# A change to a kernel

A Trainium2 kernel in raw Bass. Each change is traced through the code before it is run; then its result is given, and at the end why.

## The inputs

From the reference program:

~~~python
kernel_name = 'mk_adj_preln_d2_adj_512_1dd73d'
~~~

The reference program's inputs, by name, type and shape:

~~~text
x: float32 [128, 128, 512]
adj: float32 [128, 128, 128]
L0_gnn_W: float32 [8, 512, 64]
L0_gnn_b: float32 [8, 64]
L0_gnn_a_self: float32 [8, 64]
L0_gnn_a_neigh: float32 [8, 64]
L1_gnn_W1: float32 [1024, 512]
L1_gnn_b1: float32 [1024]
L1_gnn_gamma: float32 [1024]
L1_gnn_beta: float32 [1024]
L1_gnn_W2: float32 [512, 1024]
L1_gnn_b2: float32 [512]
~~~

## The kernel

This version passes the check below. Parts that the changes do not touch are left out, as marked.

~~~python
import concourse.bass as bass
from concourse import mybir
from contextlib import ExitStack
F32 = mybir.dt.float32
F32R = mybir.dt.float32r
ALU = mybir.AluOpType
ACT = mybir.ActivationFunctionType
X = mybir.AxisListType.X
P = 128
AHEAD = 5
UNROLL = 4
EPS = 1e-5
SLOPE = 0.2
ABSENT = -float(2 ** 36)
TINY = 1e-30
class Graph:
    def __init__(self, base, loop=None):
        self.base, self.loop = base, loop
    def plus(self, n):
        return Graph(self.base + n, self.loop)
    def within(self, total):
        return self.loop is not None or 0 <= self.base < total
    def slot(self, ring):
        return self.base % ring
    def has(self, back):
        return self.loop is not None or self.base >= back
    def count(self, back=0, per=1):
        n = (self.base + 1 - back) * per
        return n if self.loop is None else self.loop * (UNROLL * per) + n
    def uses(self, ring, per):
        n = (self.base // ring + 1) * per
        return n if self.loop is None else self.loop * (UNROLL // ring * per) + n
def turns(eng, turn, total, before={}):
    loops = (total - AHEAD - 3) // UNROLL
    for t in range(-AHEAD, 2):
        if t in before:
            before[t]()
        turn(Graph(t))
    with eng.Fori(0, loops) as k:
        for u in range(2, UNROLL + 2):
            turn(Graph(u, k))
    for t in range(2 + loops * UNROLL, total + 2):
        turn(Graph(t))
def gnn_two_layers(nc, x, xT, adj2, W0T, W0U, b0, a_diag, W1T, b1, gammaT, betaT, W2T, b2, out):
    NG, N, D = x.shape
    HEADS = b0.shape[0]
    UN = D // HEADS
    DH = W1T.shape[1]
    DC, HC = D // P, DH // P
    HALF = 512
    HH = HEADS // 2
    CB = HC // 2
    UE = UN + 1
    D2 = D // 2
    EW = 2 * HEADS
    SELF = HEADS + 2
    ROWS = HEADS + 1
    ctx = ExitStack()
    with ctx:
        def sb(name, shape, dt=F32):
            return ctx.enter_context(nc.sbuf_tensor(name, shape, dt))
        def sem(name):
            return ctx.enter_context(nc.semaphore(name))
# ... lines 64 to 66 left out
        raw = sb("raw", [P, 4, 4 * HALF])
        ident = sb("ident", [P, P])
# ... lines 69 to 75 left out
        b2_bc = sb("b2_bc", [P, D])
        t_bc = sb("t_bc", [P, D])
        gamma_beta = sb("gamma_beta", [P, 2, HC])
        x_in = sb("x_in", [P, 4, D])
        adj_in = sb("adj_in", [P, 4, 2, N])
        inc = sb("inc", [P, 2, 2, N])
        mask = sb("mask", [P, N])
# ... lines 83 to 86 left out
        G = sb("G", [P, 4, N + 2])
        G_hi, G_lo = sb("G_hi", [P, N], F32R), sb("G_lo", [P, N], F32R)
        st0 = sb("st0", [P, 6])
# ... lines 90 to 92 left out
        dev = raw[:, 3, DH:2 * DH]
# ... lines 94 to 97 left out
        xT_in = sb("xT_in", [P, 2, DC, N])
        xc = sb("xc", [P, DC, N])
        h0 = sb("h0", [P, DC, 2, N], F32R)
        feats = sb("feats", [P, 2, HEADS, UE])
        e_blk = sb("e_blk", [P, 32])
        mv0 = e_blk[:, HEADS:SELF]
        eT = sb("eT", [P, 32])
# ... lines 105 to 108 left out
        att = sb("att", [P, HEADS, N])
        att_low = sb("att_low", [P, HEADS, N])
        neg_max = sb("neg_max", [P, HEADS])
        attT = sb("attT", [P, HEADS, N])
        rden = sb("rden", [P, HEADS])
        x1 = sb("x1", [P, 2, D])
# ... lines 115 to 124 left out
        def bank(name, n=1):
            return ctx.enter_context(nc.psum_tensor(name, [P, n * HALF], F32))
        p_w1a = bank("p_w1a")
        p_w1b = bank("p_w1b")
        p_att = bank("p_att", 2)
# ... lines 130 to 133 left out
        o_sc = p_ta[:, :]
        p_G = p_tb[:, 0:N + 1]
        p_o = p_att[:, :].rearrange("p (b c) -> p b c", b=2)[:, :, 0:HH * UE].rearrange("p b (h u) -> p b h u", u=UE)
        s_in = [sem(f"s_in{i}") for i in range(4)]
        s_xT = [sem(f"s_xT{i}") for i in range(2)]
        s_out = [sem(f"s_out{i}") for i in range(2)]
        s_vectors, s_small = sem("s_vectors"), sem("s_small")
        s_raw = [sem(f"s_raw{i}") for i in range(5)]
# ... lines 142 to 144 left out
        k_hi, k_lo0, k_lo1, k_lo2 = sem("k_hi"), sem("k_lo0"), sem("k_lo1"), sem("k_lo2")
        k_sums, k_sums_sb, k_mean, k_mean_sb, k_cent = sem("k_sums"), sem("k_sums_sb"), sem("k_mean"), sem("k_mean_sb"), sem("k_cent")
        s_stats0, s_mv0, s_ve0, s_rs0, s_xc = (sem("s_" + n) for n in ("stats0", "mv0", "ve0", "rs0", "xc"))
        s_h0_hi, s_h0_lo, s_feats, s_feats_sb = (sem("s_" + n) for n in ("h0_hi", "h0_lo", "feats", "feats_sb"))
        s_e_blk, s_es_low, s_eT, s_en_out, s_en_bc, s_u = (sem("s_" + n) for n in ("e_blk", "es_low", "eT", "en_out", "en_bc", "u"))
        s_mask, s_max, s_neg_s, s_neg_m, s_shifts, s_att = (sem("s_" + n) for n in ("mask", "max", "neg_s", "neg_m", "shifts", "att"))
        s_exp, s_attT, s_attT_sb, s_o, s_rden, s_osc, s_x1 = (sem("s_" + n) for n in ("exp", "attT", "attT_sb", "o", "rden", "osc", "x1"))
        s_inc, s_sizes, s_row, s_cnt1, s_inv0, s_inv, s_beT, s_G, s_G_sb = (sem("s_" + n) for n in ("inc", "sizes", "row", "cnt1", "inv0", "inv", "beT", "G", "G_sb"))
        s_stats1, s_mv1, s_ve1, s_rs1, s_nm1, s_G_rs, s_h, s_hs, s_xh, s_rest = (sem("s_" + n) for n in ("stats1", "mv1", "ve1", "rs1", "nm1", "G_rs", "h", "hs", "xh", "rest"))
        s_hg, s_hg_hi, s_hg_lo, s_w1, s_pre, s_r = (sem("s_" + n) for n in ("hg", "hg_hi", "hg_lo", "w1", "pre", "r"))
        s_nm2a, s_nm2, s_sq2, s_ve2, s_rs2, s_rB, s_rB_out, s_rT, s_rT_hi, s_rT_lo = (sem("s_" + n) for n in ("nm2a", "nm2", "sq2", "ve2", "rs2", "rB", "rB_out", "rT", "rT_hi", "rT_lo"))
        s_w2, s_z, s_z_hi, s_z_lo, s_y, s_y_sb = (sem("s_" + n) for n in ("w2", "z", "z_hi", "z_lo", "y", "y_sb"))
        s_G_hi, s_G_lo = sem("s_G_hi"), sem("s_G_lo")
        en_rows = nc.dram_tensor("en_rows", [ROWS, N], F32, kind="Internal").ap()
        r_blocks = nc.dram_tensor("r_blocks", [P, DH], F32, kind="Internal").ap()
        block = ctx.enter_context(nc.Block())
        W0v, W1v, W2v = (w.rearrange("(c p) n -> p c n", p=P) for w in (W0T, W1T, W2T))
        PIECES = [
            (W0v, W0_hi[:, :, :, 0:D2], W0_lo[:, :, :, 0:D2]),
# ... lines 164 to 168 left out
        def piece(n):
            return raw[:, n % 4, :].rearrange("p (c n) -> p c n", c=4)
        def as_laid(n):
            return piece(n) if n else raw[:, 0, :].rearrange("p (c b n) -> p c b n", c=4, b=2)
        SMALL = 5
# ... lines 174 to 178 left out
        def _(sp):
            def nth(g):
                return g.base if g.loop is None else g.loop * UNROLL + g.base
            def load_x(g):
                sp.dma_start(x_in[:, g.slot(4), :], x[bass.ds(nth(g), 1), :, :].rearrange("a p d -> p (a d)")).then_inc(s_in[g.slot(4)], 16)
            def load_adj(g):
                if g.has(4):
                    sp.wait_ge(s_inc, g.count(4))
                    sp.wait_ge(s_mask, g.count(4))
                    sp.wait_ge(s_row, g.count(4))
                sp.dma_start(adj_in[:, g.slot(4), :, :], adj2[bass.ds(nth(g), 1), :, :, :].rearrange("a p t n -> p (a t) n")).then_inc(s_in[g.slot(4)], 16)
            def load(g):
                load_x(g)
                load_adj(g)
            def load_xT(g):
                if g.has(2):
                    sp.wait_ge(s_xc, g.count(2))
                sp.dma_start(xT_in[:, g.slot(2), :, :],
                             xT[bass.ds(nth(g), 1), :, :, :].rearrange("a p c n -> p (a c) n")).then_inc(s_xT[g.slot(2)], 16)
            def load_last_piece():
                sp.wait_ge(k_hi, 1)
                sp.wait_ge(k_lo0, 1)
                sp.dma_start(piece(4), PIECES[4][0]).then_inc(s_raw[4], 16)
            def bc(v, n):
                return v.rearrange("(a n) -> a n", a=1).broadcast_to([P, n])
            load(Graph(0))
            load_xT(Graph(0))
            sp.dma_start(a_sb[:, :, :, :], a_diag).then_inc(s_vectors, 16)
            load(Graph(1))
            def turn(t):
                g = t.plus(4)
                if g.within(NG) and (g.loop is not None or g.base >= 2):
                    load_xT(g)
                if t.plus(5).within(NG) and (t.loop is not None or t.base >= -1):
                    load_adj(t.plus(5))
                if g.within(NG + 2):
                    sp.wait_ge(s_eT, g.count())
                    for q in range(4):
                        sp.dma_start(en_rows[:, 32 * q:32 * (q + 1)], eT[32 * q:32 * q + ROWS, :]).then_inc(s_en_out, 16)
                    sp.wait_ge(s_en_out, g.count(per=64))
                    sp.dma_start(u[:, g.slot(2), :, :].rearrange("p h n -> p (h n)"),
                                 en_rows.rearrange("(a h) n -> a (h n)", a=1).broadcast_to([P, ROWS * N])).then_inc(s_en_bc, 16)
                g = t.plus(-2)
                if g.within(NG):
                    sp.wait_ge(s_y_sb, g.count())
                    sp.dma_start(out[bass.ds(nth(g), 1), :, :].rearrange("a p d -> p (a d)"), y[:, g.slot(2), :]).then_inc(s_out[g.slot(2)], 16)
                g = t
                if g.within(NG):
                    sp.wait_ge(s_rB, g.count())
                    sp.dma_start(r_blocks[:, :], rB).then_inc(s_rB_out, 16)
                    sp.wait_ge(s_rB_out, g.count(per=16))
                    for c in range(4):
                        sp.dma_start(rT[32 * c:32 * (c + 1), :].rearrange("a (k q b) -> a k q b", q=4, b=32),
                                     r_blocks.rearrange("(q a) (k c b) -> c a k q b", q=4, c=4, b=32)[c]).then_inc(s_rT, 16)
            def setup_rest():
                load_xT(Graph(1))
                sp.dma_start(b0_bc[:, :], bc(b0.rearrange("h u -> (h u)"), D)).then_inc(s_small, 16)
                sp.dma_start(gamma_beta[:, 0, :], gammaT).then_inc(s_small, 16)
                sp.dma_start(gamma_beta[:, 1, :], betaT).then_inc(s_small, 16)
                load(Graph(2))
                load(Graph(3))
                sp.dma_start(b1_bc[:, :], bc(b1, DH)).then_inc(s_small, 16)
                sp.dma_start(b2_bc[:, :], bc(b2, D)).then_inc(s_small, 16)
                load_last_piece()
            turns(sp, turn, NG, {-3: setup_rest})
            for i in range(2):
                sp.wait_ge(s_out[i], 16 * (NG // 2))
        @block.gpsimd
        def _(pool):
# ... lines 248 to 258 left out
            def rstd(g, mv, ve, rs, s_mv, s_ve, s_rs):
                pool.wait_ge(s_mv, g.count())
                nc.gpsimd.tensor_tensor(ve[:, :], mv[:, 1:2], eps[:, :], ALU.add).then_inc(s_ve, 1)
                pool.wait_ge(s_ve, g.count())
                nc.gpsimd.tensor_tensor(rs, ve[:, :], halfpow[:, :], ALU.pow).then_inc(s_rs, 1)
            def turn(t):
                g = t.plus(2)
                if g.within(NG):
                    pool.wait_ge(s_mask, g.count())
                    pool.wait_ge(s_en_bc, g.plus(2).count(per=16))
                    nc.gpsimd.tensor_tensor(u[:, g.slot(2), 0:HEADS, :], u[:, g.slot(2), 0:HEADS, :],
                                            mask[:, :].unsqueeze(1).broadcast_to([P, HEADS, N]), ALU.add).then_inc(s_u, 1)
                g = t.plus(4)
                if g.within(NG):
                    pool.wait_ge(s_xT[g.slot(2)], g.uses(2, 16))
                    pool.wait_ge(s_en_bc, g.count(per=16))
# ... lines 275 to 280 left out
                if g.within(NG):
                    if g.has(2):
                        pool.wait_ge(s_z, g.count(2))
                    pool.wait_ge(s_ve2, g.count())
                    nc.gpsimd.tensor_tensor(rs2[:, g.slot(2):g.slot(2) + 1], ve2[:, :], halfpow[:, :], ALU.pow).then_inc(s_rs2, 1)
                    s, s4 = g.slot(2), g.slot(4)
                    if g.plus(2).within(NG):
                        pool.wait_ge(s_shifts, g.plus(2).count())
                    pool.wait_ge(s_hs, g.count())
                    pool.wait_ge(s_x1, g.count())
                    nc.gpsimd.tensor_tensor(rest[s4], x1[:, s, :], rest[s4], ALU.add).then_inc(s_xh, 1)
# ... lines 292 to 316 left out
                                            ALU.subtract).then_inc(s_G_lo, 1)
                    pool.wait_ge(s_z_hi, g.count())
                    nc.gpsimd.tensor_tensor(z_lo[:, :], z[:, :], z_hi[:, :], ALU.subtract).then_inc(s_z_lo, 1)
                g = t.plus(5)
                if g.within(NG):
                    if g.has(1):
                        pool.wait_ge(s_rs0, g.count(1))
# ... lines 324 to 329 left out
        def _(act):
            def rounded(n):
                act.wait_ge(s_raw[n], 16)
                if n >= 3:
                    act.wait_ge(k_cent, n - 2)
                nc.scalar.activation(PIECES[n][1], as_laid(n), ACT.Copy).then_inc(k_hi, 1)
            def copy_sums():
                act.wait_ge(k_sums, 1)
                nc.scalar.activation(sums_sb[0:2, :], p_w1a[0:2, :], ACT.Copy).then_inc(k_sums_sb, 1)
            def copy_means():
                act.wait_ge(k_mean, 2)
                act.wait_ge(k_lo1, 2)
                nc.scalar.activation(mean_sb, p_w1a[:, :], ACT.Copy, scale=1.0 / DH).then_inc(k_mean_sb, 1)
                nc.scalar.activation(t_bc[:, :], p_tb[:, :], ACT.Copy).then_inc(k_mean_sb, 1)
# ... lines 344 to 350 left out
            def exps(g, half):
                act.wait_ge(s_shifts, g.count())
                if g.has(1):
                    act.wait_ge(s_attT, g.count(1))
                    act.wait_ge(s_att, g.count(1, per=2))
                for i in range(half * HH, (half + 1) * HH):
                    nc.scalar.activation(att[:, i, :], u[:, g.slot(2), i, :], ACT.Exp, bias=shifts[:, 0, i:i + 1])
                    last = nc.scalar.activation(att_low[:, i, :], u[:, g.slot(2), i, :], ACT.Exp, bias=shifts[:, 1, i:i + 1],
                                                scale=SLOPE)
                last.then_inc(s_exp, 1)
            def turn(t):
                if t.plus(1).within(NG):
                    exps(t.plus(1), 1)
                g = t.plus(3)
                if g.within(NG):
                    act.wait_ge(s_xc, g.count())
                    if g.has(1):
# ... lines 368 to 376 left out
                    if g.has(1):
                        act.wait_ge(s_nm2, g.count(1))
                    nc.scalar.activation(nm2a[:, :], sum2[:, 0:1], ACT.Copy, scale=-1.0 / DH).then_inc(s_nm2a, 1)
                g = t.plus(2)
                if g.within(NG):
                    act.wait_ge(s_in[g.slot(4)], g.uses(4, 32))
                    if g.has(1):
                        act.wait_ge(s_u, g.count(1))
                    nc.scalar.activation(mask[:, :], adj_in[:, g.slot(4), 0, :], ACT.Identity, bias=absent[:, :],
                                         scale=-ABSENT).then_inc(s_mask, 1)
                g = t
                if g.within(NG):
                    act.wait_ge(s_pre, g.count(per=2))
                    nc.scalar.activation(r[:, HALF:DH], r[:, HALF:DH], ACT.Relu, accum_out=sum2[:, 1:2]).then_inc(s_r, 1)
                g = t.plus(1)
                if g.within(NG):
                    act.wait_ge(s_attT, g.count())
                    if g.has(1):
                        act.wait_ge(s_o, g.count(1))
                    nc.scalar.activation(attT[:, :, :].rearrange("p h n -> p (h n)"), p_att[:, :],
                                         ACT.Copy).then_inc(s_attT_sb, 1)
                if t.base == -1:
                    copy_sums()
                if t.base == -1:
                    copy_means()
                g = t
                if g.within(NG):
# ... lines 404 to 410 left out
                    act.wait_ge(s_nm2, g.count())
                    if g.has(1):
                        act.wait_ge(s_ve2, g.count(1))
                    nc.scalar.activation(dev, r, ACT.Square, bias=nm2[:, :], accum_out=sq2[:, :]).then_inc(s_sq2, 1)
                g = t.plus(-1)
                if g.within(NG):
                    if g.has(1):
# ... lines 418 to 427 left out
                    act.wait_ge(s_rs1, g.count())
                    act.wait_ge(s_h, g.count())
                    nc.scalar.activation(rest[g.slot(4)], h[:, g.slot(2), :], ACT.Copy, scale=rs1[:, :]).then_inc(s_hs, 1)
                if t.plus(2).within(NG):
                    exps(t.plus(2), 0)
                g = t.plus(5)
                if g.within(NG) and (g.loop is not None or g.base >= 4):
                    act.wait_ge(s_x1, g.count(4))
                    n = g.base if g.loop is None else g.loop * UNROLL + g.base
                    act.dma_start(x_in[:, g.slot(4), :], x[bass.ds(n, 1), :, :].rearrange("a p d -> p (a d)")).then_inc(s_in[g.slot(4)], 16)
                g = t.plus(1)
                if g.within(NG):
                    act.wait_ge(s_nm1, g.count())
# ... lines 441 to 470 left out
            def setup_w1a():
                rounded(1)
            def setup_w1b():
                rounded(2)
            def setup_w2b():
                rounded(4)
            turns(act, turn, NG, {-2: setup_w1a, -1: setup_w1b, 0: setup_w2b})
        @block.vector
        def _(dve):
            nc.vector.memset(e_blk[:, :], 0.0).then_inc(k_e_pad, 1)
            dve.wait_ge(k_e_pad, 1)
            def rest_of(n, lo):
                dve.wait_ge(k_hi, n + 1)
                nc.vector.tensor_tensor(PIECES[n][2], as_laid(n), PIECES[n][1], ALU.subtract).then_inc(lo, 1)
            def setup_w0():
                rest_of(0, k_lo0)
                dve.wait_ge(k_wa, 1)
                nc.vector.tensor_copy(W0_hi[:, :, 0, D2:D2 + EW], wa_ps).then_inc(k_wa_hi, 1)
                dve.wait_ge(k_wa_hi, 1)
                nc.vector.tensor_tensor(W0_lo[:, :, 0, D2:D2 + EW], wa_ps, W0_hi[:, :, 0, D2:D2 + EW], ALU.subtract).then_inc(k_wa_lo, 1)
            def centre(m):
                for c in range(CB):
                    last = nc.vector.scalar_tensor_tensor(
                        piece(3 + m)[:, c, :], piece(3 + m)[:, c, :], gamma_beta[:, 0, m * CB + c:m * CB + c + 1],
                        mean_sb, ALU.mult, ALU.subtract)
                last.then_inc(k_cent, 1)
            def larger(g, half):
                dve.wait_ge(s_exp, g.count(per=2) - 1 + half)
                heads = slice(half * HH, (half + 1) * HH)
                nc.vector.tensor_tensor(att[:, heads, :], att[:, heads, :], att_low[:, heads, :], ALU.max).then_inc(s_att, 1)
            def feats_of(g, b, scale):
                nc.vector.scalar_tensor_tensor(feats[:, g.slot(2), b * HH:(b + 1) * HH, 0:UN],
                                               (p_fa, p_fb)[b][:, 0:D2].rearrange("p (h u) -> p h u", u=UN), scale,
                                               b0_bc[:, b * D2:(b + 1) * D2].rearrange("p (h u) -> p h u", u=UN),
                                               ALU.mult, ALU.add).then_inc(s_feats_sb, 1)
            def turn(t):
                g = t.plus(2)
                if g.within(NG):
                    dve.wait_ge(s_feats, g.count())
                    if g.base == 0:
# ... lines 511 to 518 left out
                                            ALU.mult).then_inc(s_e_blk, 1)
                    nc.vector.tensor_scalar(e_blk[:, SELF + HEADS:SELF + EW], p_fa[:, D2 + HEADS:D2 + EW], scale, SLOPE,
                                            ALU.mult, ALU.mult).then_inc(s_es_low, 1)
                    if g.has(2):
                        dve.wait_ge(s_o, g.count(2))
                    feats_of(g, 0, scale)
                m = t.plus(4)
                if m.within(NG + 2):
                    if g.within(NG):
                        dve.wait_ge(s_e_blk, g.count())
# ... lines 529 to 549 left out
                        dve.wait_ge(s_rB, g.count(1))
                    nc.vector.scalar_tensor_tensor(r[:, 0:HALF], p_w1a[:, :], inv[:, g.slot(4), 0:1],
                                                   b1_bc[:, 0:HALF], ALU.mult, ALU.add).then_inc(s_pre, 1)
                if t.plus(1).within(NG):
                    larger(t.plus(1), 1)
                g = t.plus(3)
                if g.within(NG):
                    dve.wait_ge(s_h0_hi, g.count())
                    nc.vector.scalar_tensor_tensor(h0[:, :, 1, :], xc[:, :, :], 0.0, h0[:, :, 0, :],
                                                   ALU.max, ALU.subtract).then_inc(s_h0_lo, 1)
                g = t.plus(2)
                if g.within(NG):
                    dve.wait_ge(s_in[g.slot(4)], g.uses(4, 32))
                    if g.has(2):
                        dve.wait_ge(s_G, g.count(2))
                        dve.wait_ge(s_beT, g.count(2))
# ... lines 566 to 605 left out
                    rest_of(1, k_lo1)
                g = t.plus(2)
                if g.within(NG):
                    dve.wait_ge(s_u, g.count())
                    nc.vector.reduce_max(neg_max[:, :], u[:, g.slot(2), 0:HEADS, :], X, negate=True).then_inc(s_max, 1)
                    dve.wait_ge(s_max, g.count())
                    nc.vector.tensor_tensor(neg_s[:, :], neg_max[:, :], e_blk[:, SELF:SELF + HEADS], ALU.subtract).then_inc(s_neg_s, 1)
# ... lines 613 to 630 left out
                if g.within(NG):
                    dve.wait_ge(s_osc, g.count())
                    if g.has(2):
                        dve.wait_ge(s_xh, g.count(2))
                    nc.vector.scalar_tensor_tensor(x1[:, s, :], o_sc, 0.0, x_in[:, g.slot(4), :],
                                                   ALU.max, ALU.add).then_inc(s_x1, 1)
                    dve.wait_ge(s_x1, g.count())
                    nc.vector.bn_stats(st1[:, :], x1[:, s, :]).then_inc(s_stats1, 1)
# ... lines 639 to 662 left out
                    dve.wait_ge(k_mean_sb, 2)
                    centre(0)
                    centre(1)
                if t.plus(2).within(NG):
                    larger(t.plus(2), 0)
                g = t.plus(-1)
                if g.within(NG):
                    dve.wait_ge(s_w2, g.count())
                    dve.wait_ge(s_rs2, g.count())
                    if g.has(1):
                        dve.wait_ge(s_z_lo, g.count(1))
                    nc.vector.scalar_tensor_tensor(z[:, :], p_w1a[:, :], rs2[:, g.slot(2):g.slot(2) + 1], t_bc[:, :],
                                                   ALU.mult, ALU.add).then_inc(s_z, 1)
                g = t.plus(5)
                if g.within(NG):
                    dve.wait_ge(s_in[g.slot(4)], g.uses(4, 32))
                    nc.vector.bn_stats(st0[:, :], x_in[:, g.slot(4), :]).then_inc(s_stats0, 1)
                    dve.wait_ge(s_stats0, g.count())
                    if g.has(1):
                        dve.wait_ge(s_ve0, g.count(1))
# ... lines 683 to 685 left out
                    nc.vector.tensor_tensor(hg_lo[:, :], p_w1b[:, :], hg_hi[:, :], ALU.subtract).then_inc(s_hg_lo, 1)
                if g.within(NG):
                    nc.vector.bn_aggr(mv0, st0[:, :]).then_inc(s_mv0, 1)
            turns(dve, turn, NG, {-3: setup_w0})
        @block.tensor
        def _(pe):
            mm = nc.tensor.matmul
# ... lines 693 to 700 left out
            def sums():
                pe.wait_ge(s_raw[3], 16)
                pe.wait_ge(s_raw[4], 16)
                pe.wait_ge(s_small, SMALL * 16)
                for c in range(HC):
                    last = mm(p_w1a[0:2, :], gamma_beta[:, :, c],
                              piece(3 + c // CB)[:, c % CB, :], start=c == 0, stop=c == HC - 1)
                last.then_inc(k_sums, 1)
            def spread():
                pe.wait_ge(k_sums_sb, 1)
                for row, dst in ((0, p_w1a), (1, p_tb)):
                    mm(dst[:, :], ident[0:2, row:row + 1].broadcast_to([2, P]), sums_sb[0:2, :],
                       start=True, stop=True).then_inc(k_mean, 1)
            def three(dst, hi, lo, w_hi, w_lo, first, final):
                mm(dst, hi, w_hi, start=first, stop=False)
                mm(dst, hi, w_lo, start=False, stop=False)
                return mm(dst, lo, w_hi, start=False, stop=final)
            def high(dst, hi, w_hi, w_lo, first):
                mm(dst, hi, w_hi, start=first, stop=False)
                mm(dst, hi, w_lo, start=False, stop=False)
            def low(dst, lo, w_hi, final):
                return mm(dst, lo, w_hi, start=False, stop=final)
            def part(c):
                return slice(c * P, (c + 1) * P)
            def hidden(g, half, dst):
                n = slice(half * HALF, (half + 1) * HALF)
                for c in range(DC):
                    high(dst[:, :], hg_hi[:, part(c)], W1_hi[:, c, n], W1_lo[:, c, n], c == 0)
                pe.wait_ge(s_hg_lo, g.count())
                for c in range(DC):
                    last = low(dst[:, :], hg_lo[:, part(c)], W1_hi[:, c, n], c == DC - 1)
                last.then_inc(s_w1, 1)
            def features(c, b):
                dst, n = ((p_fa, D2 + EW), (p_fb, D2))[b]
                return three(dst[:, 0:n], h0[:, c, 0, :], h0[:, c, 1, :], W0_hi[:, c, b, 0:n], W0_lo[:, c, b, 0:n], c == 0, c == DC - 1)
            def transposes(dst, src, s):
                for c in range(HALF // P):
                    last = nc.tensor.transpose(dst[:, c * P:(c + 1) * P], src[:, c * P:(c + 1) * P], ident[:, :])
                last.then_inc(s, 1)
            def turn(t):
# ... lines 741 to 752 left out
                        pe.wait_ge(s_G_sb, g.plus(3).count())
                    three(p_tb[:, :], G_hi[:, :], G_lo[:, :], z_hi[:, :], z_lo[:, :],
                          True, True).then_inc(s_y, 1)
                g = t.plus(1)
                if g.within(NG):
                    pe.wait_ge(s_att, g.count(per=2))
                    if g.has(1):
                        pe.wait_ge(s_osc, g.count(1))
                    for i in range(HEADS):
                        last = nc.tensor.transpose(p_att[:, i * N:(i + 1) * N], att[:, i, :], ident[:, :])
                    last.then_inc(s_attT, 1)
                g = t.plus(3)
                if g.within(NG):
                    pe.wait_ge(s_h0_lo, g.count())
                    if g.base == 0:
# ... lines 768 to 773 left out
                        features(c, 1)
                g = t.plus(1)
                if g.within(NG):
                    pe.wait_ge(s_attT_sb, g.count())
                    pe.wait_ge(s_feats_sb, g.count(per=2))
                    for i in range(HEADS):
                        last = mm(p_o[:, i // HH, i % HH, :], attT[:, i, :], feats[:, g.slot(2), i, :], start=True, stop=True)
                    last.then_inc(s_o, 1)
                if t.base == -1:
                    pe.wait_ge(s_G_sb, 1)
# ... lines 784 to 794 left out
                    for c in range(HC):
                        last = low(p_w1a[:, :], rT_lo[:, part(c)], W2_hi[:, c, :], c == HC - 1)
                    last.then_inc(s_w2, 1)
                g = t.plus(3)
                if g.within(NG):
                    features(2, 0)
                g = t.plus(1)
# ... lines 802 to 807 left out
                        last = mm(p_w1b[:, c * P:(c + 1) * P], h[:, g.slot(2), c * P:(c + 1) * P], G_rs[:, :],
                                  start=True, stop=True)
                    last.then_inc(s_hg, 1)
                g = t.plus(3)
                if g.within(NG):
                    features(2, 1)
                    features(3, 0)
# ... lines 815 to 826 left out
            def setup_w1():
                pe.wait_ge(k_lo1, 2)
                pe.wait_ge(k_mean_sb, 2)
            turns(pe, turn, NG, {-1: sums, 0: setup_w1})
_INS = ["x", "xT", "adj2", "W0T", "W0U", "b0", "a_diag", "W1T", "b1", "gammaT", "betaT", "W2T", "b2"]
def kernel(x, adj, L0_gnn_W, L0_gnn_b, L0_gnn_a_self, L0_gnn_a_neigh, L1_gnn_W1, L1_gnn_b1, L1_gnn_gamma,
# ... lines 833 to 855 left out
    for name in _INS:
        a = np.ascontiguousarray(laid[name])
        arrays[f"in_{name}"] = a
        args.append(nc.dram_tensor(f"in_{name}", a.shape, mybir.dt.from_np(a.dtype), kind="ExternalInput").ap())
    out = nc.dram_tensor("out", arrays["in_x"].shape, F32, kind="ExternalOutput").ap()
# ... lines 861 to 864 left out
~~~

## The check

Each version is built for the chip and then run in the instruction-level simulator with its race detector on. The run must end, and the outputs must be finite and agree with the reference within bounds. A version can fail by a data race, a semaphore race, a deadlock, NaN or inf, wrong values, a read of memory that it has not written, or a refusal by the build. The simulator fills memory that was never written with NaN and refuses most reads of bytes that still belong to an earlier tile.

## Change 1, to the kernel above

~~~diff
--- before.py
+++ after.py
@@ -7,7 +7,7 @@
 ACT = mybir.ActivationFunctionType
 X = mybir.AxisListType.X
 P = 128
-AHEAD = 5
+AHEAD = 6
 UNROLL = 4
 EPS = 1e-5
 SLOPE = 0.2
@@ -76,7 +76,8 @@
         b2_bc = sb("b2_bc", [P, D])
         t_bc = sb("t_bc", [P, D])
         gamma_beta = sb("gamma_beta", [P, 2, HC])
-        x_in = sb("x_in", [P, 4, D])
+        x_in = sb("x_in", [P, 2, D])
+        x_res = sb("x_res", [P, 2, D])
         adj_in = sb("adj_in", [P, 4, 2, N])
         inc = sb("inc", [P, 2, 2, N])
         mask = sb("mask", [P, N])
@@ -98,7 +99,7 @@
         xT_in = sb("xT_in", [P, 2, DC, N])
         xc = sb("xc", [P, DC, N])
         h0 = sb("h0", [P, DC, 2, N], F32R)
-        feats = sb("feats", [P, 2, HEADS, UE])
+        feats = sb("feats", [P, 4, HEADS, UE])
         e_blk = sb("e_blk", [P, 32])
         mv0 = e_blk[:, HEADS:SELF]
         eT = sb("eT", [P, 32])
@@ -135,6 +136,8 @@
         p_G = p_tb[:, 0:N + 1]
         p_o = p_att[:, :].rearrange("p (b c) -> p b c", b=2)[:, :, 0:HH * UE].rearrange("p b (h u) -> p b h u", u=UE)
         s_in = [sem(f"s_in{i}") for i in range(4)]
+        s_xin = [sem(f"s_xin{i}") for i in range(2)]
+        s_res = [sem(f"s_res{i}") for i in range(2)]
         s_xT = [sem(f"s_xT{i}") for i in range(2)]
         s_out = [sem(f"s_out{i}") for i in range(2)]
         s_vectors, s_small = sem("s_vectors"), sem("s_small")
@@ -148,7 +151,7 @@
         s_h0_hi, s_h0_lo, s_feats, s_feats_sb = (sem("s_" + n) for n in ("h0_hi", "h0_lo", "feats", "feats_sb"))
         s_e_blk, s_es_low, s_eT, s_en_out, s_en_bc, s_u = (sem("s_" + n) for n in ("e_blk", "es_low", "eT", "en_out", "en_bc", "u"))
         s_mask, s_max, s_neg_s, s_neg_m, s_shifts, s_att = (sem("s_" + n) for n in ("mask", "max", "neg_s", "neg_m", "shifts", "att"))
-        s_exp, s_attT, s_attT_sb, s_o, s_rden, s_osc, s_x1 = (sem("s_" + n) for n in ("exp", "attT", "attT_sb", "o", "rden", "osc", "x1"))
+        s_exp, s_attB, s_attB_out, s_attT, s_o, s_rden, s_osc, s_x1 = (sem("s_" + n) for n in ("exp", "attB", "attB_out", "attT", "o", "rden", "osc", "x1"))
         s_inc, s_sizes, s_row, s_cnt1, s_inv0, s_inv, s_beT, s_G, s_G_sb = (sem("s_" + n) for n in ("inc", "sizes", "row", "cnt1", "inv0", "inv", "beT", "G", "G_sb"))
         s_stats1, s_mv1, s_ve1, s_rs1, s_nm1, s_G_rs, s_h, s_hs, s_xh, s_rest = (sem("s_" + n) for n in ("stats1", "mv1", "ve1", "rs1", "nm1", "G_rs", "h", "hs", "xh", "rest"))
         s_hg, s_hg_hi, s_hg_lo, s_w1, s_pre, s_r = (sem("s_" + n) for n in ("hg", "hg_hi", "hg_lo", "w1", "pre", "r"))
@@ -157,6 +160,9 @@
         s_G_hi, s_G_lo = sem("s_G_hi"), sem("s_G_lo")
         en_rows = nc.dram_tensor("en_rows", [ROWS, N], F32, kind="Internal").ap()
         r_blocks = nc.dram_tensor("r_blocks", [P, DH], F32, kind="Internal").ap()
+        att_blocks = nc.dram_tensor("att_blocks", [P, HEADS * N], F32, kind="Internal").ap()
+        def attB(g):
+            return raw[:, 1, 0:DH] if g.loop is None and g.base < 2 else dev
         block = ctx.enter_context(nc.Block())
         W0v, W1v, W2v = (w.rearrange("(c p) n -> p c n", p=P) for w in (W0T, W1T, W2T))
         PIECES = [
@@ -180,7 +186,7 @@
             def nth(g):
                 return g.base if g.loop is None else g.loop * UNROLL + g.base
             def load_x(g):
-                sp.dma_start(x_in[:, g.slot(4), :], x[bass.ds(nth(g), 1), :, :].rearrange("a p d -> p (a d)")).then_inc(s_in[g.slot(4)], 16)
+                sp.dma_start(x_in[:, g.slot(2), :], x[bass.ds(nth(g), 1), :, :].rearrange("a p d -> p (a d)")).then_inc(s_xin[g.slot(2)], 16)
             def load_adj(g):
                 if g.has(4):
                     sp.wait_ge(s_inc, g.count(4))
@@ -206,7 +212,7 @@
             sp.dma_start(a_sb[:, :, :, :], a_diag).then_inc(s_vectors, 16)
             load(Graph(1))
             def turn(t):
-                g = t.plus(4)
+                g = t.plus(5)
                 if g.within(NG) and (g.loop is not None or g.base >= 2):
                     load_xT(g)
                 if t.plus(5).within(NG) and (t.loop is not None or t.base >= -1):
@@ -226,21 +232,35 @@
                 if g.within(NG):
                     sp.wait_ge(s_rB, g.count())
                     sp.dma_start(r_blocks[:, :], rB).then_inc(s_rB_out, 16)
+                g = t.plus(2)
+                if g.within(NG):
+                    sp.wait_ge(s_attB, g.count())
+                    sp.dma_start(att_blocks[:, :], attB(g)).then_inc(s_attB_out, 16)
+                g = t
+                if g.within(NG):
                     sp.wait_ge(s_rB_out, g.count(per=16))
                     for c in range(4):
                         sp.dma_start(rT[32 * c:32 * (c + 1), :].rearrange("a (k q b) -> a k q b", q=4, b=32),
                                      r_blocks.rearrange("(q a) (k c b) -> c a k q b", q=4, c=4, b=32)[c]).then_inc(s_rT, 16)
+                g = t.plus(2)
+                if g.within(NG):
+                    sp.wait_ge(s_attB_out, g.count(per=16))
+                    if g.has(1):
+                        sp.wait_ge(s_o, g.count(1))
+                    for c in range(4):
+                        sp.dma_start(attT[32 * c:32 * (c + 1), :, :].rearrange("a k (q b) -> a k q b", b=32),
+                                     att_blocks.rearrange("(q a) (k c b) -> c a k q b", q=4, c=4, b=32)[c]).then_inc(s_attT, 16)
             def setup_rest():
                 load_xT(Graph(1))
                 sp.dma_start(b0_bc[:, :], bc(b0.rearrange("h u -> (h u)"), D)).then_inc(s_small, 16)
                 sp.dma_start(gamma_beta[:, 0, :], gammaT).then_inc(s_small, 16)
                 sp.dma_start(gamma_beta[:, 1, :], betaT).then_inc(s_small, 16)
-                load(Graph(2))
-                load(Graph(3))
+                load_adj(Graph(2))
+                load_adj(Graph(3))
                 sp.dma_start(b1_bc[:, :], bc(b1, DH)).then_inc(s_small, 16)
                 sp.dma_start(b2_bc[:, :], bc(b2, D)).then_inc(s_small, 16)
                 load_last_piece()
-            turns(sp, turn, NG, {-3: setup_rest})
+            turns(sp, turn, NG, {-4: setup_rest})
             for i in range(2):
                 sp.wait_ge(s_out[i], 16 * (NG // 2))
         @block.gpsimd
@@ -262,13 +282,13 @@
                 pool.wait_ge(s_ve, g.count())
                 nc.gpsimd.tensor_tensor(rs, ve[:, :], halfpow[:, :], ALU.pow).then_inc(s_rs, 1)
             def turn(t):
-                g = t.plus(2)
+                g = t.plus(3)
                 if g.within(NG):
                     pool.wait_ge(s_mask, g.count())
                     pool.wait_ge(s_en_bc, g.plus(2).count(per=16))
                     nc.gpsimd.tensor_tensor(u[:, g.slot(2), 0:HEADS, :], u[:, g.slot(2), 0:HEADS, :],
                                             mask[:, :].unsqueeze(1).broadcast_to([P, HEADS, N]), ALU.add).then_inc(s_u, 1)
-                g = t.plus(4)
+                g = t.plus(5)
                 if g.within(NG):
                     pool.wait_ge(s_xT[g.slot(2)], g.uses(2, 16))
                     pool.wait_ge(s_en_bc, g.count(per=16))
@@ -284,8 +304,8 @@
                     pool.wait_ge(s_ve2, g.count())
                     nc.gpsimd.tensor_tensor(rs2[:, g.slot(2):g.slot(2) + 1], ve2[:, :], halfpow[:, :], ALU.pow).then_inc(s_rs2, 1)
                     s, s4 = g.slot(2), g.slot(4)
-                    if g.plus(2).within(NG):
-                        pool.wait_ge(s_shifts, g.plus(2).count())
+                    if g.plus(3).within(NG):
+                        pool.wait_ge(s_shifts, g.plus(3).count())
                     pool.wait_ge(s_hs, g.count())
                     pool.wait_ge(s_x1, g.count())
                     nc.gpsimd.tensor_tensor(rest[s4], x1[:, s, :], rest[s4], ALU.add).then_inc(s_xh, 1)
@@ -317,7 +337,7 @@
                                             ALU.subtract).then_inc(s_G_lo, 1)
                     pool.wait_ge(s_z_hi, g.count())
                     nc.gpsimd.tensor_tensor(z_lo[:, :], z[:, :], z_hi[:, :], ALU.subtract).then_inc(s_z_lo, 1)
-                g = t.plus(5)
+                g = t.plus(6)
                 if g.within(NG):
                     if g.has(1):
                         pool.wait_ge(s_rs0, g.count(1))
@@ -351,7 +371,7 @@
             def exps(g, half):
                 act.wait_ge(s_shifts, g.count())
                 if g.has(1):
-                    act.wait_ge(s_attT, g.count(1))
+                    act.wait_ge(s_attB, g.count(1))
                     act.wait_ge(s_att, g.count(1, per=2))
                 for i in range(half * HH, (half + 1) * HH):
                     nc.scalar.activation(att[:, i, :], u[:, g.slot(2), i, :], ACT.Exp, bias=shifts[:, 0, i:i + 1])
@@ -359,9 +379,9 @@
                                                 scale=SLOPE)
                 last.then_inc(s_exp, 1)
             def turn(t):
-                if t.plus(1).within(NG):
-                    exps(t.plus(1), 1)
-                g = t.plus(3)
+                if t.plus(2).within(NG):
+                    exps(t.plus(2), 1)
+                g = t.plus(4)
                 if g.within(NG):
                     act.wait_ge(s_xc, g.count())
                     if g.has(1):
@@ -377,9 +397,9 @@
                     if g.has(1):
                         act.wait_ge(s_nm2, g.count(1))
                     nc.scalar.activation(nm2a[:, :], sum2[:, 0:1], ACT.Copy, scale=-1.0 / DH).then_inc(s_nm2a, 1)
-                g = t.plus(2)
-                if g.within(NG):
-                    act.wait_ge(s_in[g.slot(4)], g.uses(4, 32))
+                g = t.plus(3)
+                if g.within(NG):
+                    act.wait_ge(s_in[g.slot(4)], g.uses(4, 16))
                     if g.has(1):
                         act.wait_ge(s_u, g.count(1))
                     nc.scalar.activation(mask[:, :], adj_in[:, g.slot(4), 0, :], ACT.Identity, bias=absent[:, :],
@@ -388,13 +408,6 @@
                 if g.within(NG):
                     act.wait_ge(s_pre, g.count(per=2))
                     nc.scalar.activation(r[:, HALF:DH], r[:, HALF:DH], ACT.Relu, accum_out=sum2[:, 1:2]).then_inc(s_r, 1)
-                g = t.plus(1)
-                if g.within(NG):
-                    act.wait_ge(s_attT, g.count())
-                    if g.has(1):
-                        act.wait_ge(s_o, g.count(1))
-                    nc.scalar.activation(attT[:, :, :].rearrange("p h n -> p (h n)"), p_att[:, :],
-                                         ACT.Copy).then_inc(s_attT_sb, 1)
                 if t.base == -1:
                     copy_sums()
                 if t.base == -1:
@@ -411,6 +424,7 @@
                     act.wait_ge(s_nm2, g.count())
                     if g.has(1):
                         act.wait_ge(s_ve2, g.count(1))
+                        act.wait_ge(s_attB_out, g.plus(1).count(per=16))
                     nc.scalar.activation(dev, r, ACT.Square, bias=nm2[:, :], accum_out=sq2[:, :]).then_inc(s_sq2, 1)
                 g = t.plus(-1)
                 if g.within(NG):
@@ -428,13 +442,20 @@
                     act.wait_ge(s_rs1, g.count())
                     act.wait_ge(s_h, g.count())
                     nc.scalar.activation(rest[g.slot(4)], h[:, g.slot(2), :], ACT.Copy, scale=rs1[:, :]).then_inc(s_hs, 1)
-                if t.plus(2).within(NG):
-                    exps(t.plus(2), 0)
-                g = t.plus(5)
-                if g.within(NG) and (g.loop is not None or g.base >= 4):
-                    act.wait_ge(s_x1, g.count(4))
+                if t.plus(3).within(NG):
+                    exps(t.plus(3), 0)
+                def row(g):
                     n = g.base if g.loop is None else g.loop * UNROLL + g.base
-                    act.dma_start(x_in[:, g.slot(4), :], x[bass.ds(n, 1), :, :].rearrange("a p d -> p (a d)")).then_inc(s_in[g.slot(4)], 16)
+                    return x[bass.ds(n, 1), :, :].rearrange("a p d -> p (a d)")
+                g = t.plus(7)
+                if g.within(NG) and (g.loop is not None or g.base >= 2):
+                    act.wait_ge(s_stats0, g.count(2))
+                    act.dma_start(x_in[:, g.slot(2), :], row(g)).then_inc(s_xin[g.slot(2)], 16)
+                g = t.plus(3)
+                if g.within(NG):
+                    if g.has(2):
+                        act.wait_ge(s_x1, g.count(2))
+                    act.dma_start(x_res[:, g.slot(2), :], row(g)).then_inc(s_res[g.slot(2)], 16)
                 g = t.plus(1)
                 if g.within(NG):
                     act.wait_ge(s_nm1, g.count())
@@ -499,12 +520,12 @@
                 heads = slice(half * HH, (half + 1) * HH)
                 nc.vector.tensor_tensor(att[:, heads, :], att[:, heads, :], att_low[:, heads, :], ALU.max).then_inc(s_att, 1)
             def feats_of(g, b, scale):
-                nc.vector.scalar_tensor_tensor(feats[:, g.slot(2), b * HH:(b + 1) * HH, 0:UN],
+                nc.vector.scalar_tensor_tensor(feats[:, g.slot(4), b * HH:(b + 1) * HH, 0:UN],
                                                (p_fa, p_fb)[b][:, 0:D2].rearrange("p (h u) -> p h u", u=UN), scale,
                                                b0_bc[:, b * D2:(b + 1) * D2].rearrange("p (h u) -> p h u", u=UN),
                                                ALU.mult, ALU.add).then_inc(s_feats_sb, 1)
             def turn(t):
-                g = t.plus(2)
+                g = t.plus(3)
                 if g.within(NG):
                     dve.wait_ge(s_feats, g.count())
                     if g.base == 0:
@@ -519,10 +540,10 @@
                                             ALU.mult).then_inc(s_e_blk, 1)
                     nc.vector.tensor_scalar(e_blk[:, SELF + HEADS:SELF + EW], p_fa[:, D2 + HEADS:D2 + EW], scale, SLOPE,
                                             ALU.mult, ALU.mult).then_inc(s_es_low, 1)
-                    if g.has(2):
-                        dve.wait_ge(s_o, g.count(2))
+                    if g.has(4):
+                        dve.wait_ge(s_o, g.count(4))
                     feats_of(g, 0, scale)
-                m = t.plus(4)
+                m = t.plus(5)
                 if m.within(NG + 2):
                     if g.within(NG):
                         dve.wait_ge(s_e_blk, g.count())
@@ -550,16 +571,16 @@
                         dve.wait_ge(s_rB, g.count(1))
                     nc.vector.scalar_tensor_tensor(r[:, 0:HALF], p_w1a[:, :], inv[:, g.slot(4), 0:1],
                                                    b1_bc[:, 0:HALF], ALU.mult, ALU.add).then_inc(s_pre, 1)
-                if t.plus(1).within(NG):
-                    larger(t.plus(1), 1)
-                g = t.plus(3)
+                if t.plus(2).within(NG):
+                    larger(t.plus(2), 1)
+                g = t.plus(4)
                 if g.within(NG):
                     dve.wait_ge(s_h0_hi, g.count())
                     nc.vector.scalar_tensor_tensor(h0[:, :, 1, :], xc[:, :, :], 0.0, h0[:, :, 0, :],
                                                    ALU.max, ALU.subtract).then_inc(s_h0_lo, 1)
                 g = t.plus(2)
                 if g.within(NG):
-                    dve.wait_ge(s_in[g.slot(4)], g.uses(4, 32))
+                    dve.wait_ge(s_in[g.slot(4)], g.uses(4, 16))
                     if g.has(2):
                         dve.wait_ge(s_G, g.count(2))
                         dve.wait_ge(s_beT, g.count(2))
@@ -606,6 +627,16 @@
                     rest_of(1, k_lo1)
                 g = t.plus(2)
                 if g.within(NG):
+                    dve.wait_ge(s_att, g.count(per=2))
+                    if g.base == 0:
+                        dve.wait_ge(k_lo1, 1)
+                    if g.has(1):
+                        dve.wait_ge(s_attT, g.count(1, per=64))
+                    if t.within(NG):
+                        dve.wait_ge(s_sq2, t.count())
+                    nc.vector.transpose(attB(g), att[:, :, :].rearrange("p h n -> p (h n)")).then_inc(s_attB, 1)
+                g = t.plus(3)
+                if g.within(NG):
                     dve.wait_ge(s_u, g.count())
                     nc.vector.reduce_max(neg_max[:, :], u[:, g.slot(2), 0:HEADS, :], X, negate=True).then_inc(s_max, 1)
                     dve.wait_ge(s_max, g.count())
@@ -632,7 +663,8 @@
                     dve.wait_ge(s_osc, g.count())
                     if g.has(2):
                         dve.wait_ge(s_xh, g.count(2))
-                    nc.vector.scalar_tensor_tensor(x1[:, s, :], o_sc, 0.0, x_in[:, g.slot(4), :],
+                    dve.wait_ge(s_res[s], g.uses(2, 16))
+                    nc.vector.scalar_tensor_tensor(x1[:, s, :], o_sc, 0.0, x_res[:, s, :],
                                                    ALU.max, ALU.add).then_inc(s_x1, 1)
                     dve.wait_ge(s_x1, g.count())
                     nc.vector.bn_stats(st1[:, :], x1[:, s, :]).then_inc(s_stats1, 1)
@@ -663,8 +695,8 @@
                     dve.wait_ge(k_mean_sb, 2)
                     centre(0)
                     centre(1)
-                if t.plus(2).within(NG):
-                    larger(t.plus(2), 0)
+                if t.plus(3).within(NG):
+                    larger(t.plus(3), 0)
                 g = t.plus(-1)
                 if g.within(NG):
                     dve.wait_ge(s_w2, g.count())
@@ -673,10 +705,10 @@
                         dve.wait_ge(s_z_lo, g.count(1))
                     nc.vector.scalar_tensor_tensor(z[:, :], p_w1a[:, :], rs2[:, g.slot(2):g.slot(2) + 1], t_bc[:, :],
                                                    ALU.mult, ALU.add).then_inc(s_z, 1)
-                g = t.plus(5)
-                if g.within(NG):
-                    dve.wait_ge(s_in[g.slot(4)], g.uses(4, 32))
-                    nc.vector.bn_stats(st0[:, :], x_in[:, g.slot(4), :]).then_inc(s_stats0, 1)
+                g = t.plus(6)
+                if g.within(NG):
+                    dve.wait_ge(s_xin[g.slot(2)], g.uses(2, 16))
+                    nc.vector.bn_stats(st0[:, :], x_in[:, g.slot(2), :]).then_inc(s_stats0, 1)
                     dve.wait_ge(s_stats0, g.count())
                     if g.has(1):
                         dve.wait_ge(s_ve0, g.count(1))
@@ -686,7 +718,7 @@
                     nc.vector.tensor_tensor(hg_lo[:, :], p_w1b[:, :], hg_hi[:, :], ALU.subtract).then_inc(s_hg_lo, 1)
                 if g.within(NG):
                     nc.vector.bn_aggr(mv0, st0[:, :]).then_inc(s_mv0, 1)
-            turns(dve, turn, NG, {-3: setup_w0})
+            turns(dve, turn, NG, {-4: setup_w0})
         @block.tensor
         def _(pe):
             mm = nc.tensor.matmul
@@ -753,15 +785,7 @@
                         pe.wait_ge(s_G_sb, g.plus(3).count())
                     three(p_tb[:, :], G_hi[:, :], G_lo[:, :], z_hi[:, :], z_lo[:, :],
                           True, True).then_inc(s_y, 1)
-                g = t.plus(1)
-                if g.within(NG):
-                    pe.wait_ge(s_att, g.count(per=2))
-                    if g.has(1):
-                        pe.wait_ge(s_osc, g.count(1))
-                    for i in range(HEADS):
-                        last = nc.tensor.transpose(p_att[:, i * N:(i + 1) * N], att[:, i, :], ident[:, :])
-                    last.then_inc(s_attT, 1)
-                g = t.plus(3)
+                g = t.plus(4)
                 if g.within(NG):
                     pe.wait_ge(s_h0_lo, g.count())
                     if g.base == 0:
@@ -774,10 +798,12 @@
                         features(c, 1)
                 g = t.plus(1)
                 if g.within(NG):
-                    pe.wait_ge(s_attT_sb, g.count())
+                    pe.wait_ge(s_attT, g.count(per=64))
+                    if g.has(1):
+                        pe.wait_ge(s_osc, g.count(1))
                     pe.wait_ge(s_feats_sb, g.count(per=2))
                     for i in range(HEADS):
-                        last = mm(p_o[:, i // HH, i % HH, :], attT[:, i, :], feats[:, g.slot(2), i, :], start=True, stop=True)
+                        last = mm(p_o[:, i // HH, i % HH, :], attT[:, i, :], feats[:, g.slot(4), i, :], start=True, stop=True)
                     last.then_inc(s_o, 1)
                 if t.base == -1:
                     pe.wait_ge(s_G_sb, 1)
@@ -795,7 +821,7 @@
                     for c in range(HC):
                         last = low(p_w1a[:, :], rT_lo[:, part(c)], W2_hi[:, c, :], c == HC - 1)
                     last.then_inc(s_w2, 1)
-                g = t.plus(3)
+                g = t.plus(4)
                 if g.within(NG):
                     features(2, 0)
                 g = t.plus(1)
@@ -808,7 +834,7 @@
                         last = mm(p_w1b[:, c * P:(c + 1) * P], h[:, g.slot(2), c * P:(c + 1) * P], G_rs[:, :],
                                   start=True, stop=True)
                     last.then_inc(s_hg, 1)
-                g = t.plus(3)
+                g = t.plus(4)
                 if g.within(NG):
                     features(2, 1)
                     features(3, 0)
~~~

### Trace

1. The diff, in order:
- `AHEAD` 5 to 6.
- `x_in` goes from ring 4 to ring 2; `x_res` is new, ring 2.
- `feats` goes from ring 2 to ring 4.
- `s_xin`, `s_res`, `s_attB` and `s_attB_out` are new; `s_attT_sb` goes.
- `att_blocks` (DRAM) is new. `attB(g)` is `raw[:, 1, 0:DH]` for unrolled graphs 0 and 1, else `dev`.
- SP: `x_in` loads move to `s_xin`, `load_xT` and the en rows move to t+5, and `attB` to `att_blocks` to `attT` DMAs are added for t+2. Setup moves to -4.
- Pool: stages 2, 4, 5 become 3, 5, 6; the shifts wait becomes `plus(3)`.
- Act: `exps` moves one turn earlier, the mask moves to t+3, the copy of `attT` is removed, Square gains a wait on `s_attB_out`, the `x_in` load moves to t+7, and an `x_res` load is added.
- DVE: stages move one turn earlier, a 32x32 transpose into `attB` is added, and `x1` reads `x_res`.
- PE: the attention transposes are removed; `o` waits for 64 per graph.

2. Loop bounds. `loops = (NG - 9) // 4`, and the last looped turn is at most 1 + NG - 9 = NG-8. The largest offset is `t.plus(7)`, giving NG-1. No looped turn reaches past the data. The tail then runs unrolled from `2 + loops * 4` through t = NG+1.

3. `x_in` with ring 2. SP loads graphs 0 and 1. Act loads graph t+7 from graph 2 on (turn -5), after `s_stats0 >= g.count(2)`, which is 1 for graph 2. DVE raises it to 1 in turn -6. `s_xin[0]` is 16 for graph 0 and 32 for graph 2; the reader asks `uses(2, 16)`, the same numbers. The load of graph 2 cannot start before `bn_stats` of graph 0 ends. Closed.

4. `x_res`. Graph g=t+3 is loaded after `s_x1 >= g-1`, meaning `x1` of graph g-2, the previous user of the slot. `dve.wait_ge(s_res[s], g.uses(2, 16))` stands before its read. Graph 0 is loaded in turn -3 and graph 1 in turn -2. The bytes are written under this name before the read.

5. Adjacency. `s_in` now gets only the 16 of `load_adj`. The printed readers use `uses(4, 16)`: 16 for graph 0, 32 for graph 4. Graphs 2 and 3 come from `setup_rest` in turn -4, before masks are wanted in turns -1 and 0. The printed counts agree.

6. Layout of the new transpose. N = 128 and HEADS * N = DH = 1024 fit the views. DVE gives B[32q+a, 128k+32c+b] = att[32q+b, 128k+32c+a]. The DMA places this at attT[32c+a, k, 32q+b], which is the full transpose per head. The Trainium skill's VectorE page says a DVE transpose works on 32x32 blocks only; the DRAM pass supplies the block exchange. Four DMAs of 16 give 64 per graph, as PE asks.

7. `attT` and `att_blocks` reuse. SP waits `s_o` of g-1 before writing `attT`. Before `att_blocks` of g is written, SP waits `s_attB` of g, which DVE posts after `s_attT >= 64 * g`, so the reads of g-1 have landed. Each full count means landed data, as the DMA page of the Trainium skill states.

8. `att` reuse. `exps(t+3, 0)` waits `s_attB` of t+2 and both `s_att` of t+2. In DVE turn t both `larger(t+2, 1)` and the transpose precede `larger(t+3, 0)`. No printed cycle here.

9. `feats` reuse. Graph g waits `s_o` of g-4, matching ring 4. The constant column's fill is left out. PE's removed block held the `s_osc` wait for `p_att`; the same wait now stands before the `o` matmuls.

10. Is `raw[:, 1, 0:DH]` free for graphs 0 and 1? DVE waits `k_lo1 >= 1` for graph 0, so piece 1 has been consumed. Other aliases of `raw` are in lines left out.

11. `dev` is shared by Square and `attB`, middle trip t = 10. DVE waits `s_sq2 >= 11` before writing `attB(12)`. Act Square of graph 10 waits `g.plus(1).count(per=16)` = (11 + 1) * 16 = 192. SP's `attB_out` for graphs 0 to 11 gives 12 * 16 = 192, the last of them issued in SP turn 9. The middle trip balances. The first guarded trip, t = 1, asks 3 * 16 = 48, reached by graphs 0, 1, 2, with graph 2 issued in turn 0.

12. Could the new DVE wait on `s_sq2` close a cycle in turn t? Square(t) needs `s_nm2` of t, whose producer is in lines left out, as are the lines before Square; no cycle is shown.

13. Last trip of the same wait, t = NG-1. Act is inside `g = t`, `if g.within(NG)`, and NG-1 is within. The guard is `if g.has(1)`, true for NG-1 >= 1. The value asked is `g.plus(1).count(per=16)` with base NG, so (NG + 1) * 16.

14. Who can supply it? `s_attB_out` is a new name with one increment site: `sp.dma_start(att_blocks[:, :], attB(g)).then_inc(s_attB_out, 16)` under `g = t.plus(2)`, `if g.within(NG)`. Graphs 0 to NG-1 pass, in SP turns -2 to NG-3. The total is NG * 16. In SP turns NG-2 and later g is NG or more and nothing is added.

15. Does `within` or a clamp hide this? `count` returns `(base + 1 - back) * per` with no bound, and `plus` keeps no total. The turn is unrolled (t = NG-1 exceeds NG-8), so `loop` is None and the number is literal. With NG = 128, Act asks 2064 and the semaphore stops at 2048.

16. Consequence. Act never issues Square for graph NG-1, so `s_sq2` stays at NG-1. `s_ve2` for that graph depends on the squared sum, Pool blocks on it before `rs2`, and DVE blocks on `s_rs2` before `z` of graph NG-1. `y` of the last graph never appears, and SP's final waits on `s_out` cannot all be met.

17. Weighing. Rings, counts and layout balance in the middle. The aliases of `raw` and the `feats` fill remain unseen. The unmet wait on the last graph is certain on every schedule, since no increment exists for it. The forecast is a hang in Act's turn NG-1.

Verdict before the run: it deadlocks (chance of passing: 3 in 100).

### Result

The version deadlocked.

~~~text
DeadlockException: Deadlock detected!
simulate(): machine quiescent with 10 timeline(s) still parked — deadlock:
  The program has branches, so an instruction said to be still to come may never run.
  Core 0: ACT is stuck at I-2507 (Activation, kernel.py:428): s_attB_out (Sem158) is 2048 and must be >= 2064. Everything found on this core that adds to it has run; SP I-611 (DMACopy, kernel.py:238) is the last in program order.
  Core 0: SP is stuck at I-642 (DMACopy, kernel.py:230): s_y_sb (Sem204) is 126 and must be >= 127. DVE I-4202 (TensorScalarPtr, kernel.py:612) would add 1, but comes 2 instructions after I-4198, where DVE is stuck; 1 more instruction would add to it.
  Core 0: PE is stuck at I-6028 (EventSemaphore, just before kernel.py:747): s_z_lo (Sem202) is 126 and must be >= 127. PL I-1274 (TensorTensor, kernel.py:339) would add 1, but comes 6 instructions after I-1264, where PL is stuck; 1 more instruction would add to it.
  Core 0: DVE is stuck at I-4198 (TensorTensor, kernel.py:565): s_rT_hi (Sem197) is 127 and must be >= 128. ACT I-2521 (Activation, kernel.py:485) would add 1, but comes 9 instructions after I-2507, where ACT is stuck.
  Core 0: PL is stuc
~~~

## Trying a fix

Steps 13 to 15 found this. ACT's line shows s_attB_out at 2048, which is 128 * 16, against 2064, which is 129 * 16: graph NG has no increment. The wait needs a guard for whether graph g+1 exists; the PL line is cut.

~~~diff
--- before.py
+++ after.py
@@ -425,5 +425,6 @@
                     if g.has(1):
                         act.wait_ge(s_ve2, g.count(1))
-                        act.wait_ge(s_attB_out, g.plus(1).count(per=16))
+                        if g.plus(1).within(NG):
+                            act.wait_ge(s_attB_out, g.plus(1).count(per=16))
                     nc.scalar.activation(dev, r, ACT.Square, bias=nm2[:, :], accum_out=sq2[:, :]).then_inc(s_sq2, 1)
                 g = t.plus(-1)
~~~

The guard drops only the wait of graph NG-1. The last read of dev as attB is for graph NG-1, and Square of graph NG-2 already waited for it, so the last Square stays ordered. Looped turns keep the wait, because within is true there. The other printed forward counts are guarded or supplied up to NG+1. The run reached the last graph, so the remaining risk is an end value or a race in lines left out. Chance of passing: 88 in 100.

The patched version passed the check.

The run confirms that the guard clears the hang in the simulator; the patched version was not run on a chip. The patch cures the fault: it drops a wait that nothing could meet and gives up no overlap and no part of the change. In the forecast, "The other printed forward counts are guarded" guesses at a left-out line for `pe.wait_ge(s_G_sb, g.plus(3).count())`, whose guard is not printed.

## Why change 1 failed

The rule that decides the case is that a wait may ask no more than its suppliers ever add, and that `within` on `g` does not bound a count taken from `g.plus(1)`. It comes from `count`, from the guard of the one supplier, and from the message. Before the change no attention data passed through `dev`, so Square needed no count from a later graph.

A chip would hang too: the Trainium skill's page on debugging hangs names unsatisfiable semaphore waits as a cause. The chip case is not run.

The trace in hindsight. The forecast was right, by the real cause. Steps 13 to 15 decided it.

Step 16 is false in "DVE blocks on `s_rs2`". DVE is stuck earlier, on `s_rT_hi`, at 127 where 128 is asked. The step also understates the damage: `s_y_sb` stands at 126, so SP stops at the output DMA of graph 126, before its final waits.

Steps 5, 9, 10 and 12 leaned on left-out lines. The patched version's pass settles the doubts about the `raw` aliases, the `feats` fill and a possible cycle through `s_nm2` for the simulator only.

To carry over. When an added wait counts ahead with `g.plus(1)`, compare the value asked at the last graph with the total of all increments, because the guard on `g` does not bound `g.plus(1)`.
